# A change to a kernel

A Trainium2 kernel in Tile. Each change is traced through the code before it is run; then its result is given, and at the end why.

## The inputs

From the reference program:

~~~python
kernel_name = 'mk_decoder_preln_d2_seqx_r8_4de48b'
~~~

The reference program's inputs, by name, type and shape:

~~~text
x: float32 [64, 64, 256]
ctx_512: float32 [64, 64, 64]
L0_attn_norm_scale: float32 [256]
L0_attn_in_proj_w: float32 [256, 1284]
L0_attn_conv_weight: float32 [4, 512]
L0_attn_conv_bias: float32 [512]
L0_attn_A_log: float32 [4]
L0_attn_dt_bias: float32 [4]
L0_attn_D: float32 [512]
L0_attn_out_proj_w: float32 [512, 256]
L0_xattn_Wq: float32 [2048, 256]
L0_xattn_w_kc_q: float32 [16, 128, 192]
L0_xattn_w_kc_kv: float32 [16, 128, 64]
L0_xattn_W_qr: float32 [16, 192, 64]
L0_xattn_W_kr: float32 [16, 64, 64]
L0_xattn_Wo: float32 [256, 2048]
L0_ffn_Wr: float32 [256, 7]
L0_ffn_br: float32 [7]
L0_ffn_gate_bias: float32 [7]
L0_ffn_Wup: float32 [7, 256, 256]
L0_ffn_bup: float32 [7, 256]
L0_ffn_Wgate: float32 [7, 256, 256]
L0_ffn_bgate: float32 [7, 256]
L0_ffn_Wdown: float32 [7, 256, 256]
L0_ffn_bdown: float32 [7, 256]
L0_ffn_Wsu: float32 [256, 256]
L0_ffn_bsu: float32 [256]
L0_ffn_Wsg: float32 [256, 256]
L0_ffn_bsg: float32 [256]
L0_ffn_Wsd: float32 [256, 256]
L0_ffn_bsd: float32 [256]
L1_attn_time_decay: float32 [256]
L1_attn_time_first: float32 [256]
L1_attn_time_mix_key: float32 [1, 1, 256]
L1_attn_time_mix_value: float32 [1, 1, 256]
L1_attn_time_mix_receptance: float32 [1, 1, 256]
L1_attn_Wk: float32 [256, 256]
L1_attn_Wv: float32 [256, 256]
L1_attn_Wr: float32 [256, 256]
L1_attn_Wo: float32 [256, 256]
L1_ffn_gate_w: float32 [64, 256]
L1_ffn_mask_up_w: float32 [8, 256, 8]
L1_ffn_gate_proj_w: float32 [8, 176, 256]
L1_ffn_up_proj_w: float32 [8, 176, 256]
L1_ffn_down_proj_w: float32 [8, 256, 176]
L1_ffn_inv_map: int32 [8, 8]
~~~

## The kernel

This version passes the check below. Parts that the changes do not touch are left out, as marked.

~~~python
import concourse.bass as bass
import concourse.tile as tile
from concourse import mybir
F32 = mybir.dt.float32
I32 = mybir.dt.int32
AF = mybir.ActivationFunctionType
ALU = mybir.AluOpType
AX = mybir.AxisListType
PSUM = bass.MemoryType.PSUM
P = 128
D = 256
TB = 512
NT = TB // P
S = 64
NB = TB // S
HB = NB // 2
HT = TB // 2
# ... lines 18 to 20 left out
NBLK = 8
# ... lines 22 to 26 left out
ET = 256
SLOTS = NBLK * TB
ET_PER_E = NBLK * TB // ET
# ... lines 30 to 33 left out
def bc(ap, axis, n):
    ap = ap.unsqueeze(axis)
    shape = list(ap.shape)
    shape[axis] = n
    return ap.to_broadcast(shape)
class Engine:
    def __init__(self, plan, name, engine):
        self.plan, self.name, self.real = plan, name, engine
# ... lines 42 to 49 left out
class Plan:
    ROOM, SOON, LAST = "room", "soon", 1000
# ... lines 52 to 58 left out
        self.use, self.rings, self.marks = {}, {}, {}
        self.banks, self.bank_of, self.first_at = [], {}, {}
        self.table, self.now, self.end, self.end_dma = None, 0.0, 0.0, 0.0
# ... lines 62 to 92 left out
    def enter(self, engine, op, a, kw):
# ... lines 94 to 126 left out
        end = start + t + (170 if engine == "tensor" else 0)
        if "dma" in op:
            n = min(self.columns(x) * int(x.shape[0]) for x in aps)
            self.moved = max(self.moved, end) + 4 * n / 260
            end = self.moved + 2000
        self.use[name] = [r for r in self.use[name] if not (lo <= r[0] and r[1] <= hi)] + [[lo, hi, end, end, engine]]
# ... lines 133 to 141 left out
    def mark(self, *key):
        self.marks[key] = max(self.end, self.end_dma, self.now)
    def take(self):
        return self.banks.pop(0)[1]
    def give(self, *tiles):
        for t in tiles:
            self.banks.append((max(max(u[2], u[3]) for u in self.use[t.name]), self.bank_of.pop(t.name)))
        self.banks.sort()
    def spawn(self, stream, at=0.0, rank=None, n=0):
        self.count += 1
        self.queue.append((max(at, self.start), self.rank if rank is None else rank, self.count, stream, n))
# ... lines 153 to 157 left out
    def begin(self, item):
        at, rank, count, stream, n = item
        if n:
            at = max(at, self.banks[n - 1][0])
        return max(at, self.free.get(self.first_at.get(self.place(stream)), 0.0)), rank, count
    def play(self, streams, fillers=()):
        self.queue, self.held, self.count, self.start = [], [], 0, min(self.free.values())
# ... lines 165 to 170 left out
        while self.held or any(id(x[3]) not in waiting for x in self.queue):
            ready = [x for x in self.queue if x[4] <= len(self.banks)]
            if not ready:
                raise RuntimeError(f"streams wait for {[(h[1], h[4]) for h in self.held][:8]}")
# ... lines 175 to 195 left out
class Net:
    def __init__(self, tc, io):
        self.tc, self.io = tc, io
        self.nc = self.plan = Plan(tc.nc)
        self.give = self.plan.give
        self.wpools = {}
    def pool(self, name, side, bufs=1):
        return self.tc.alloc_tile_pool(name=name, bufs=bufs, side=side, reuse_waits="tile")
    def load(self, out, in_):
        self.nc.sync.dma_start(out, in_)
    def setup(self):
        nc, io = self.nc, self.io
        self.cp = self.tc.alloc_tile_pool(name="const", bufs=1, side="left")
# ... lines 209 to 211 left out
        self.ident = self.cp.tile([P, P], F32, name="ident")
# ... lines 213 to 224 left out
    def mm(self, shape, name):
        i = self.plan.take()
        t = self.pp.tile(shape, F32, tag=f"bank{i}", bufs=1, name=name)
        self.plan.bank_of[t.name] = i
        return t
    def open_psum(self, n):
        self.plan.banks = [(0.0, i) for i in range(n)]
        self.pp = self.tc.alloc_tile_pool(name="psum", bufs=1, space=PSUM, reuse_waits="tile")
# ... lines 233 to 246 left out
    def neg_mean_times(self, wk, mv, rs, tag="ln_nm"):
# ... lines 248 to 256 left out
        ps = self.mm([P, 2, HT], name)
# ... lines 258 to 261 left out
    def add_to_x(self, n, ps):
        self.nc.vector.tensor_add(self.x[:, n], self.x[:, n], ps)
    def w_ssm(self, side):
        nc, io = self.nc, self.io
        wp = self.pool("w_ssm", side)
# ... lines 267 to 269 left out
        vec = wp.tile([P, 26], F32, name="ssm_vec")
# ... lines 271 to 294 left out
        def t(n):
            return wk.tile(list(raw.shape), F32, tag="sp_" + n, bufs=1, name="sp_" + n)
# ... lines 297 to 311 left out
    def ssm_front(self, wk, w, n, f):
        nc, te, v, gp = self.nc, self.nc.tensor, self.nc.vector, self.nc.gpsimd
        mark, spawn = self.plan.mark, self.plan.spawn
        n0 = 2 * n
# ... lines 316 to 333 left out
        ps = self.turned(h, "sf_hT_ps")
# ... lines 335 to 337 left out
        hT = wk.tile([P, 2, HT], F32, tag="sf_hT", bufs=1, name="sf_hT")
# ... lines 339 to 368 left out
        def gate(q):
            yield [1]
            pg = proj(q * P, (q + 1) * P)
# ... lines 372 to 398 left out
            bct = f["bc"] = wk.tile([P, 2, HT], F32, tag="sf_bc", bufs=2, name="sf_bc")
# ... lines 400 to 410 left out
    def after(*marks):
        return [m for m in marks if isinstance(m, int) or m[1] >= 0]
    def ssm_tile(self, wk, w, n, t, f):
        nc, te, v, gp = self.nc, self.nc.tensor, self.nc.vector, self.nc.gpsimd
        tok = slice(t * P, (t + 1) * P)
# ... lines 416 to 448 left out
        py = self.mm([P, 4, P], "py")
# ... lines 450 to 467 left out
        wp = self.pool("w_xattn", side)
# ... lines 469 to 482 left out
        nc, te, io = self.nc, self.nc.tensor, self.io
# ... lines 484 to 502 left out
        py = self.mm([96, 2, 4, S], "xp_py")
# ... lines 504 to 532 left out
    def xattn_front(self, wk, w, n, f):
        nc, te, v, gp = self.nc, self.nc.tensor, self.nc.vector, self.nc.gpsimd
        mark = self.plan.mark
# ... lines 536 to 555 left out
        ps = self.mm([P, HB, P], "kvT_ps")
# ... lines 557 to 566 left out
        ps = self.turned(h, "xn_hT_ps")
        yield
        hT = wk.tile([P, 2, HT], F32, tag="xn_hT", bufs=1, name="xn_hT")
# ... lines 570 to 588 left out
    def xattn_tile(self, wk, w, n, t, f):
        nc, te, v, gp = self.nc, self.nc.tensor, self.nc.vector, self.nc.gpsimd
        yield self.after(("q", n, 0), ("q", n, 1), ("att", n - 1, t))
        p = wk.tile([P, 16, S], F32, tag="p", bufs=2, name="p")
        mx = wk.tile([P, 16], F32, tag="mx", bufs=2, name="mx")
        for g in range(2):
            yield [1]
            hs = slice(8 * g, 8 * g + 8)
            sc = self.mm([P, 8, S], "sc")
# ... lines 598 to 643 left out
    def w_moe(self, side):
        wp = self.pool("w_moe", side)
        nc, io = self.nc, self.io
# ... lines 647 to 652 left out
        w["before"] = wp.tile([P, P], F32, name="moe_before")
# ... lines 654 to 664 left out
        w["at"] = wp.tile([P, NBLK, 2, NT], F32, name="moe_at")
# ... lines 666 to 682 left out
    def moe_front(self, wk, w, b):
        nc, te, v, gp = self.nc, self.nc.tensor, self.nc.vector, self.nc.gpsimd
        def t(n, s, bufs=1):
            return wk.tile(s, F32, tag="mr_" + n, bufs=bufs, name="mr_" + n)
# ... lines 687 to 694 left out
        hT = wk.tile([P, 2, TB], F32, tag="mr_hT", bufs=1, name="mr_hT")
        for c in range(2):
            yield [1]
            ps = self.mm([P, TB], "hT_ps")
            for i in range(NT):
                te.transpose(ps[:, i * P:(i + 1) * P], ha[0][:, i, c * P:(c + 1) * P], self.ident)
            yield
            (v.tensor_copy if c else nc.scalar.copy)(hT[:, c], ps)
            self.give(ps)
        yield
        self.load(self.hTd[b], hT)
        self.plan.mark("rows", b)
        nc.scalar.copy(ha[1][:, :, 0:D], ha[0][:, :, 0:D])
        yield [1]
        pl = self.mm([P, NT, 7], "pl")
        for i in range(NT):
            for c in range(2):
                te.matmul(pl[:, i], hT[:, c, i * P:(i + 1) * P], w["r"][:, c], start=c == 0, stop=c == 1)
        yield
        gate, bg, eq, s1 = t("gate", [P, NT, 7]), t("bg", [P, NT, 7]), t("eq", [P, NT, 7]), t("s1", [P, NT])
        oh = w["oh"][:, b]
        v.tensor_add(gate, pl, bc(w["br"], 1, NT))
        self.give(pl)
        v.tensor_add(bg, gate, bc(w["gb"], 1, NT))
        for k in range(2):
            v.tensor_reduce(s1, bg, AX.X, ALU.max)
            v.tensor_tensor(eq, bg, bc(s1, 2, 7), ALU.is_equal)
            v.tensor_mul(eq, eq, bc(w["rank"], 1, NT))
            v.tensor_reduce(s1, eq, AX.X, ALU.max)
            v.tensor_tensor(oh[:, k], eq, bc(s1, 2, 7), ALU.is_equal)
            if k == 0:
                v.scalar_tensor_tensor(bg, oh[:, 0], -3e38, bg, ALU.mult, ALU.add)
        yield
        both, run = t("both", [P, NT, 7]), w["run"][b % 2]
        v.tensor_add(both, oh[:, 0], oh[:, 1])
        v.tensor_copy(run[:, 0], w["total"])
        for i in range(NT):
            v.tensor_add(run[:, i + 1], run[:, i], both[:, i])
        w["total"] = run[:, NT]
        yield
        sel, g2, mx, s2 = t("sel", [P, 2, NT, 7]), t("g2", [P, 2, NT]), t("mx", [P, NT]), t("s2", [P, NT])
        v.tensor_mul(sel, oh, bc(gate, 1, 2))
        v.tensor_reduce(g2, sel, AX.X, ALU.add)
        v.tensor_tensor(mx, g2[:, 0], g2[:, 1], ALU.max)
        v.tensor_sub(g2, g2, bc(mx, 1, 2))
# ... lines 740 to 744 left out
        te.matmul(rk, w["before"], both, start=True, stop=False)
        te.matmul(rk, w["ones"], run[:, 0:NT], start=False, stop=True)
        yield
        slot = t("slot", [P, NT, 7])
        v.tensor_add(slot, rk, bc(w["slot"], 1, NT))
        self.give(rk)
        v.tensor_mul(sel, oh, bc(slot, 1, 2))
        at = w["at"][:, b]
        v.tensor_reduce(at, sel, AX.X, ALU.add)
        v.tensor_copy(w["slots"][:, b], at)
        v.tensor_add(s2, g2[:, 0], g2[:, 1])
        v.reciprocal(s2, s2)
        for k in range(2):
            v.tensor_mul(ha[k][:, :, D:D + 1].rearrange("p n o -> p (n o)"), g2[:, k], s2)
# ... lines 759 to 765 stand in the diff
        yield [("x", NBLK - 1)]
        for k in range(i * 8 * P, ROWS, 16 * P):
            self.load(w["hs"][k:k + 8 * P].rearrange("(p i) d -> p i d", i=8), bc(w["zero"], 1, 8))
            yield
        self.plan.mark("zeros", i)
    def moe_row(self, w, at, row):
        self.nc.gpsimd.memset(w["gap"], 0.0)
        s = self.nc.gpsimd.indirect_dma_start(w["hs"], bass.IndirectOffsetOnAxis(at, 0), row, None).ins
        self.tc.declare_no_dep(s, group="moe_rows", reason="slots differ")
        self.tc.add_to_no_dep_group("moe_rows", s)
        w["scatters"].append(s)
    def moe_tables(self, wk, w):
        nc, v = self.nc, self.nc.vector
        def t(n, s):
            return wk.tile(s, F32, tag="mt_" + n, bufs=1, name="mt_" + n)
        cnt = self.mm([P, 7], "cnt")
        nc.tensor.matmul(cnt, w["ones"], w["total"], start=True, stop=True)
        gt, n, end = t("gt", [P, 7, ET_PER_E]), t("n", [P, 7]), t("end", [P, 7])
        v.tensor_tensor(gt, bc(cnt, 2, ET_PER_E), bc(w["thr"], 1, 7), ALU.is_gt)
        self.give(cnt)
        v.tensor_reduce(n, gt, AX.X, ALU.add)
        v.tensor_tensor_scan(end, w["ones"][:, 0:7], n, 0.0, ALU.mult, ALU.add)
        past, st, tab = t("past", [1, MAXT, 7]), t("st", [1, MAXT]), t("tab", [1, 2, MAXT])
        v.tensor_tensor(past, bc(end[0:1], 1, MAXT), bc(w["num"], 2, 7), ALU.is_le)
        v.tensor_reduce(tab[:, 0], past, AX.X, ALU.add)
        v.tensor_mul(past, past, bc(n[0:1], 1, MAXT))
        v.tensor_reduce(st, past, AX.X, ALU.add)
        v.tensor_sub(st, w["num"], st)
        v.tensor_scalar(st, st, float(ET), None, ALU.mult)
        v.scalar_tensor_tensor(tab[:, 1], tab[:, 0], float(SLOTS), st, ALU.mult, ALU.add)
        w["tab"] = wk.tile([1, 2, MAXT], I32, tag="mt_int", bufs=1, name="mt_int")
        v.tensor_copy(w["tab"], tab)
        off, of, left = t("off", [P, 7]), t("of", [P, NBLK * 2 * NT, 7]), t("left", [P, NBLK * 2 * NT])
        v.tensor_sub(off, end, n)
        v.scalar_tensor_tensor(off, off, float(ET), w["slot"], ALU.mult, ALU.subtract)
        v.tensor_mul(of, w["oh"].rearrange("p b k t e -> p (b k t) e"), bc(off, 1, NBLK * 2 * NT))
        v.tensor_reduce(left, of, AX.X, ALU.add)
        v.tensor_add(left, left, w["at"].rearrange("p b k t -> p (b k t)"))
        v.tensor_copy(self.left.rearrange("p b k t -> p (b k t)"), left)
    def moe_mat(self, m, k):
        return m[:, k * 2 * D:(k + 1) * 2 * D].rearrange("p (c n) -> p c n", c=2)
    def moe_tile(self, wk, w, j):
        nc, te, v = self.nc, self.nc.tensor, self.nc.vector
        yield self.after(("tables", 0), ("tile", j - 6))
# ... lines 810 to 817 left out
        b = wk.tile([P, D], F32, tag="bias", bufs=6, name="bias")
        nc.sync.dma_start(m, self.io["moe_pack"][bass.ds(e, 1)].rearrange("o p n -> p (o n)"))
        nc.sync.dma_start(b, w["bias"][bass.ds(e, 1)].rearrange("o n -> (o n)").partition_broadcast(P))
        yield self.after(("made", j - 3), 1)
        ps = self.mm([P, 2, ET], "ht_ps")
        for c in range(2):
            for i in range(2):
                te.transpose(ps[:, c, i * P:(i + 1) * P], h[:, i, c * P:(c + 1) * P], self.ident)
        yield
        self.plan.mark("begun", j)
        hT = wk.tile([P, 2, ET], F32, tag="htT", bufs=3, name="htT")
        v.tensor_copy(hT, ps)
        self.give(ps)
        yield [1]
        ps = yield from self.expert(wk, m, hT, 3, False)
        y = wk.tile([P, 2, D], F32, tag="y", bufs=3, name="y")
        v.tensor_add(y, ps, bc(b, 1, 2))
        self.give(ps)
        yield
        for i in range(2):
            nc.scalar.activation(y[:, i], y[:, i], AF.Copy, scale=h[:, i, D:D + 1])
        self.plan.mark("made", j)
        yield
        nc.gpsimd.dma_start(self.ys[j * ET:(j + 1) * ET].rearrange("(i p) d -> p i d", p=P), y)
        self.plan.mark("tile", j)
# ... lines 843 to 854 stand in the diff
        for i in range(2):
            nc.scalar.activation(uT[:, i], pu[:, i], AF.Identity, bias=vec[:, i:i + 1])
        self.give(pu)
        yield room
# ... lines 859 to 865 stand in the diff
            nc.scalar.activation(gT[:, i], pg[:, i], AF.Silu, bias=vec[:, 2 + i:3 + i])
        self.give(pg)
        yield
        nc.vector.tensor_mul(gT, gT, uT)
        yield room
# ... lines 871 to 877 stand in the diff
        if m is not None:
            yield [Plan.ROOM]
            if ("begun", 0) in self.plan.marks:
                return
            self.shared_left.remove(n)
        yield self.after(("rows", n // 2), ("shared", n - 2))
        b = wk.tile([P, 2, 2, HT], F32, tag="hT", bufs=2, name="sh_hT")
# ... lines 885 to 891 stand in the diff
    def moe_phase(self, wk, w):
        self.ys = self.tc.dram_tile([MAXT * ET, D], F32, name="moe_ys")
        pack = wk.tile([P, PACK], F32, tag="shared", bufs=1, name="moe_shared")
        self.load(pack, self.io["moe_pack"][7])
        def tables():
            yield self.after(("route", NBLK - 1), 1)
            self.moe_tables(wk, w)
            self.plan.mark("tables", 0)
        self.shared_left = list(range(NH))
        with self.tc.manual_schedule():
# ... lines 902 to 913 stand in the diff
    def w_wkv(self, side):
        nc, io = self.nc, self.io
        wp = self.pool("w_wkv", side)
        w = dict(pool=wp)
        for n in "kvro":
            w[n] = wp.tile([P, 2, D], F32, name="wkv_" + n)
            self.load(w[n], io["L1_attn_W" + n].rearrange("(c p) n -> p c n", p=P))
        vec = wp.tile([P, 10], F32, name="wkv_vec")
        self.load(vec, io["wkv_vec"])
        w["td"], w["tf"], w["m"] = vec[:, 0:2], vec[:, 2:4], vec[:, 4:10].rearrange("p (j c) -> p j c", j=3)
        nc.scalar.activation(w["td"], w["td"], AF.Exp)
        nc.vector.tensor_scalar(w["td"], w["td"], -1.0, None, ALU.mult)
# ... lines 926 to 931 left out
    def wkv_padded(self, wk, n, fill, bufs=1):
# ... lines 933 to 935 left out
    def wkv_plain(self, wk, n, bufs=1):
        t = wk.tile([P, 2, HB * S], F32, tag="wk_" + n, bufs=bufs, name="wk_" + n)
        return t, t.rearrange("p c (b s) -> p (c b) s", s=S)
    def wkv_front(self, wk, w, n, f):
        nc, te, v, gp = self.nc, self.nc.tensor, self.nc.vector, self.nc.gpsimd
        n0 = 2 * n
        yield self.after(("collect", n), ("scan", n - 2), ("mixed", n - 1), ("ffn", n0 - WKV_LEAD))
        self.plan.mark("wkv", n)
        yield from self.norm(wk, n0, 2, "wn", f)
        rs, nm = f["rs"], f["nm"]
        h = self.normed(wk, n0, 2, rs, nm, "wk_h")
        yield [1]
        ps = self.turned(h, "wk_hT")
# ... lines 949 to 951 left out
        nc.scalar.copy(cur, ps.rearrange("p c (b s) -> p (c b) s", s=S))
        self.give(ps)
        yield
        _, d = self.wkv_plain(wk, "d")
        gp.tensor_sub(d, cur, prv)
        yield
        def mixed(j):
            t, tv = self.wkv_plain(wk, "mix", 2)
            for c in range(2):
                q = slice(c * HB, (c + 1) * HB)
                v.scalar_tensor_tensor(tv[:, q], d[:, q], w["m"][:, j, c:c + 1], prv[:, q], ALU.mult, ALU.add)
# ... lines 963 to 977 left out
        nc.scalar.copy(kp[:, :, 1:], seq(pk))
# ... lines 979 to 982 left out
        _, vs = self.wkv_plain(wk, "v", 2)
# ... lines 984 to 992 left out
    def wkv_scan(self, wk, w, n, f):
        nc, te, v, gp = self.nc, self.nc.tensor, self.nc.vector, self.nc.gpsimd
        n0 = 2 * n
        yield self.after(("mixed", n), ("scan", n - 1))
        NQ = 2 * HB
# ... lines 998 to 1001 left out
        mx = wk.tile([P, NQ, S + 1], F32, tag="wk_mx", bufs=1, name="wk_mx")
# ... lines 1003 to 1006 left out
        _, e1 = self.wkv_plain(wk, "e1")
        _, e2 = self.wkv_plain(wk, "e2")
# ... lines 1009 to 1032 left out
        dn = den[:, :, :S]
# ... lines 1034 to 1045 left out
        o, ov = self.wkv_plain(wk, "o")
# ... lines 1047 to 1057 left out
        nc, io = self.nc, self.io
        wp = self.pool("w_gqa", side)
# ... lines 1060 to 1076 left out
        nc, te, v, gp = self.nc, self.nc.tensor, self.nc.vector, self.nc.gpsimd
# ... lines 1078 to 1098 left out
    def gqa_turned(self, wk, qa, tag):
        yield [1]
        pq = self.mm([P, 4, P], "pq")
        for g in range(4):
            self.nc.tensor.transpose(pq[:, g], qa[:, g].rearrange("p k c -> p (k c)"), self.ident)
        yield
        qT = wk.tile([P, 4, P], F32, tag=tag, bufs=2, name=tag)
        self.nc.scalar.copy(qT, pq)
# ... lines 1107 to 1109 left out
    def gqa_tile(self, wk, w, n, f):
        nc, te, v, gp = self.nc, self.nc.tensor, self.nc.vector, self.nc.gpsimd
        t = n % NT
        yield self.after(("keys", n // NT), ("scan", n // 2), ("gqa", n - 2), ("ffn", n - GQA_LEAD))
        r_ = {}
        yield from self.norm(wk, n, 1, "gn", r_)
# ... lines 1116 to 1118 left out
        for g in range(4):
            gp.tensor_scalar(qa[:, g, :, 0:16].rearrange("p k (j d) -> p k j d", j=2), xg[:, g], r_["rs"], r_["nm"], ALU.mult, ALU.add)
        qT = yield from self.gqa_turned(wk, qa, "qT")
        sc = [self.mm([P, 4, 2, S], "sc") for _ in range(4)]
        for g in range(4):
            for k in range(4):
                r = slice(32 * k, 32 * k + 32)
                for j in range(2):
                    te.matmul(sc[k][j * S:(j + 1) * S, g], qT[r, g, j * S:(j + 1) * S], f["kb"][r, 2 * t + j], start=True, stop=True)
        yield
        for k in range(4):
            v.tensor_reduce(qa[:, :, k, 16:18], sc[k], AX.X, ALU.max, negate=True)
        self.give(*sc)
        qT = yield from self.gqa_turned(wk, qa, "qT2")
        ps = [self.mm([P, 2, 4, S], "st") for _ in range(4)]
        for j in range(2):
            for k in range(4):
                r = slice(32 * k, 32 * k + 32)
# ... lines 1137 to 1154 left out
        for g in range(4):
            te.transpose(po[:, g].rearrange("p k d -> p (k d)"), oT[:, g], self.ident)
        yield
        rc = wk.tile([P, 4, 8], F32, tag="rc", bufs=2, name="rc")
        v.reciprocal(rc, po[:, :, :, 8])
        at = wk.tile([P, D], F32, tag="at", bufs=2, name="at")
        v.tensor_mul(at.rearrange("p (k g d) -> p g k d", k=8, g=4), po[:, :, :, 0:8], bc(rc, 3, 8))
        self.give(po)
        yield
        gp.tensor_add(self.x[:, n], self.x[:, n], at)
        self.plan.mark("gqa", n)
    def w_ffn(self, side):
        nc, io = self.nc, self.io
# ... lines 1168 to 1187 stand in the diff
        v.tensor_scalar(w["at"], w["at"], row, None, ALU.is_equal)
        return w
    def load_ffn(self, w):
# ... lines 1191 to 1214 stand in the diff
        nc, te, v, gp = self.nc, self.nc.tensor, self.nc.vector, self.nc.gpsimd
        def t(n, s, bufs=1, tag=None):
            return wk.tile(s, F32, tag="fr_" + (tag or n), bufs=bufs, name="fr_" + n)
        group, f["n0"] = i, n0
        yield self.after(("gqa", n0 + nt - 1), ("gqa", n0 + nt - 2), ("routed", i - 1), ("ffn", self.before(i)), ("masks", 0)) + [("shared", n) for n in self.shared_left]
        yield from self.norm(wk, n0, nt, "fn", f)
        rs, nm = f["rs"], f["nm"]
        h = wk.tile([P, nt, D], F32, tag="fr_h", bufs=1, name="fr_h")
        for i in range(nt):
            gp.tensor_scalar(h[:, i], self.x[:, n0 + i], rs[:, i:i + 1], nm[:, i:i + 1], ALU.mult, ALU.add)
        yield
        hT = f["hT"] = wk.tile([P, 2, nt * P], F32, tag="hT", bufs=2, name="hT")
        for c in range(2):
            yield [1]
            ps = self.mm([P, nt * P], "hT_ps")
            for i in range(nt):
                te.transpose(ps[:, i * P:(i + 1) * P], h[:, i, c * P:(c + 1) * P], self.ident)
            yield
            (v.tensor_copy if c else nc.scalar.copy)(hT[:, c], ps)
            self.give(ps)
        yield [1]
        pl = self.mm([P, nt, S], "pl")
        for i in range(nt):
            for c in range(2):
                te.matmul(pl[:, i], hT[:, c, i * P:(i + 1) * P], w["r"][:, c], start=c == 0, stop=c == 1)
        yield
        s1, sc = t("s1", [P, nt]), t("sc", [P, nt, S], tag="A")
        v.tensor_reduce(s1, pl, AX.X, ALU.max)
        v.tensor_sub(sc, pl, bc(s1, 2, S))
        self.give(pl)
        yield
        nc.scalar.activation(sc, sc, AF.Exp)
        yield
        v.tensor_reduce(s1, sc, AX.X, ALU.add)
        v.reciprocal(s1, s1)
        v.tensor_mul(sc, sc, bc(s1, 2, S))
        yield
        m8, rest = t("m8", [P, nt, 8]), t("rest", [P, nt, S], tag="B")
        for i in range(nt):
            v.max(m8[:, i], sc[:, i])
            v.match_replace(rest[:, i], m8[:, i], sc[:, i], 0.0)
        v.tensor_sub(sc, sc, rest)
        yield [1]
        pt = self.mm([S, nt * P], "weT_ps")
        for i in range(nt):
            te.transpose(pt[:, i * P:(i + 1) * P], sc[:, i], self.ident)
        yield
        weT = t("weT", [S, nt * P])
        nc.scalar.copy(weT, pt)
        self.give(pt)
        yield [1]
        pf = self.mm([P, nt, S], "pf")
        for i in range(nt):
            te.matmul(pf[:, i], weT[:, i * P:(i + 1) * P], w["at"], start=True, stop=True)
        yield
# ... lines 1270 to 1277 stand in the diff
        v.tensor_reduce(mx, fl, AX.X, ALU.max)
        v.tensor_sub(fl, fl, bc(mx, 2, 8))
        yield
        nc.scalar.activation(fl, fl, AF.Exp)
# ... lines 1282 to 1353 stand in the diff
            for i in range(2):
                self.moe_collect(n // 2, k, 2 * (n % 2) + i)
                yield [Plan.SOON]
        self.plan.mark("collect", n)
    GROUPS = [(0, 2), (2, 2)] + [(n, NT) for n in range(NT, NBLK * NT, NT)]
    def before(self, i):
        return sum(self.GROUPS[i - 2]) - 1 if i > 1 else -1
    def layer1(self, wk, w_wkv, w_gqa, w_ffn):
        streams = [(0, x) for x in self.moe_rest(wk)] + [(1, x) for x in [self.load_ffn(w_ffn), self.prep_ffn(wk, w_ffn)]]
        fs = [{} for _ in range(NH + NBLK)]
        streams += [(n, self.collect(n)) for n in range(NH)]
        for n in range(NH):
            streams += [(n, self.wkv_front(wk, w_wkv, n, fs[n])), (n, self.wkv_scan(wk, w_wkv, n, fs[n]))]
        for b in range(NBLK):
            g = fs[NH + b]
            streams.append((2 * b, self.gqa_front(wk, w_gqa, b, g)))
            streams += [(2 * b + t // 2, self.gqa_tile(wk, w_gqa, NT * b + t, g)) for t in range(NT)]
# ... lines 1371 to 1377 stand in the diff
        streams = [(0, self.load_rest_of_x())] + [(0, self.prep_xattn(wk, w_xattn, g)) for g in range(4)]
        for n in range(NH):
            f, g = {}, {}
            streams.append((0, self.ssm_front(wk, w_ssm, n, f)))
            streams += [(0, self.ssm_tile(wk, w_ssm, n, t, f)) for t in range(2)]
            streams.append((0, self.xattn_front(wk, w_xattn, n, g)))
            streams += [(0, self.xattn_tile(wk, w_xattn, n, t, g)) for t in range(2)]
        streams += [(0, self.moe_front(wk, w_moe, b)) for b in range(NBLK - 1)] + [(0, self.moe_zeros(w_moe, i)) for i in range(2)]
        with self.tc.manual_schedule():
            self.plan.play(streams)
    def run(self):
        self.setup()
        self.ov = self.io["out"].rearrange("b s d -> (b s) d").rearrange("(n p) d -> p n d", p=P)
        w_ssm = self.w_ssm("right")
        self.plan.mark("x", 0)
# ... lines 1393 to 1395 left out
        wk = self.pool("work0", "right")
        self.layer0(wk, w_ssm, w_xattn, w_moe)
        for p in (wk, w_xattn["pool"], w_ssm["pool"], self.pp):
# ... lines 1399 to 1401 left out
        wk = self.pool("work1", "left")
        self.moe_phase(wk, w_moe)
        for p in (wk, w_moe["pool"], self.pp):
            p.release()
        w_ffn = self.w_ffn("left")
        self.open_psum(7)
        wk = self.pool("work2", "left")
        self.layer1(wk, w_wkv, w_gqa, w_ffn)
        for p in (wk, w_ffn["pool"], w_gqa["pool"], w_wkv["pool"], self.pp):
            p.release()
        self.cp.release()
def host_layout(inputs):
    import numpy as np
    a = {k: np.ascontiguousarray(np.asarray(v)) for k, v in inputs.items()}
    g = {}
    for k in ("x", "ctx_512", "L0_attn_in_proj_w", "L0_attn_dt_bias", "L0_attn_A_log", "L0_attn_out_proj_w", "L0_xattn_Wq",
              "L0_xattn_w_kc_kv", "L0_ffn_Wr", "L0_ffn_br", "L0_ffn_gate_bias", "L0_ffn_bdown", "L0_ffn_bsd",
              "L1_attn_Wk", "L1_attn_Wv", "L1_attn_Wr", "L1_attn_Wo", "L1_ffn_inv_map"):
        g[k] = a[k]
    def cols(*vs):
        return np.ascontiguousarray(np.concatenate([v.reshape(-1, P) for v in vs]).T)
    g["ssm_vec"] = cols(a["L0_attn_norm_scale"], a["L0_attn_conv_weight"], a["L0_attn_conv_bias"], a["L0_attn_D"])
    pack = [np.concatenate([a["L0_ffn_W" + n], a["L0_ffn_Ws" + n[0]][None]]).reshape(8, 2, P, D).transpose(0, 2, 1, 3).reshape(8, P, 2 * D)
            for n in ("up", "gate", "down")]
    pack += [np.concatenate([a["L0_ffn_b" + n], a["L0_ffn_bs" + n[0]][None]]).reshape(8, 2, P).transpose(0, 2, 1) for n in ("up", "gate")]
    g["moe_pack"] = np.concatenate(pack, 2)
    g["wkv_vec"] = cols(a["L1_attn_time_decay"], a["L1_attn_time_first"], a["L1_attn_time_mix_key"],
                        a["L1_attn_time_mix_value"], a["L1_attn_time_mix_receptance"])
    g["xa_kcqT"] = a["L0_xattn_w_kc_q"].transpose(2, 0, 1)
    g["xa_qrT"] = a["L0_xattn_W_qr"].transpose(2, 0, 1)
# ... lines 1432 to 1444 stand in the diff
    g["c_ident"] = np.eye(P, dtype=f32)
    g["c_U"] = (i[:, None] % S <= i[None, :S]).astype(f32)
    g["c_L"] = (same & (i[:, None] > i[None])).astype(f32)
    inv = (f32(1) / f32(10000.0) ** (np.arange(0, S, 2, dtype=f32) / f32(S))).astype(f32)
    fr = np.arange(S, dtype=f32)[:, None] * inv[None]
    sin, cos = np.repeat(np.sin(fr), 2, -1), np.repeat(np.cos(fr), 2, -1)
    sin[:, :S // 2] = -sin[:, :S // 2]
    g["c_cos"], g["c_sin"] = np.tile(cos, (2, 1)), np.tile(sin, (2, 1))
    g["c_rank"] = np.arange(7, 0, -1).astype(f32)
    g["c_slot"] = (SLOTS * np.arange(7)).astype(f32)
    g["c_thr"] = (ET * np.arange(ET_PER_E)).astype(f32)
    g["c_num"] = np.arange(MAXT).astype(f32)
# ... lines 1457 to 1462 stand in the diff
    import concourse.bacc as bacc
    from concourse.bass_utils import run_bass_kernel_spmd
    nc = bacc.Bacc("TRN2", target_bir_lowering=False, num_devices=1)
    arrays, io = {}, {}
    for name, a in host_layout(inputs).items():
        arrays[f"in_{name}_dram"] = a
        io[name] = nc.dram_tensor(f"in_{name}_dram", a.shape, mybir.dt.from_np(a.dtype), kind="ExternalInput").ap()
    io["out"] = nc.dram_tensor("out_0_dram", (64, S, D), F32, kind="ExternalOutput").ap()
    with tile.TileContext(nc) as tc:
        Net(tc, io).run()
    r = run_bass_kernel_spmd(nc, [arrays], core_ids=[0])
    return r.results[0]["out_0_dram"]
~~~

## The check

Each version is built for the chip and then run in the instruction-level simulator with its race detector on. The run must end, and the outputs must be finite and agree with the reference within bounds. A version can fail by a data race, a semaphore race, a deadlock, NaN or inf, wrong values, a read of memory that it has not written, or a refusal by the build. The simulator fills memory that was never written with NaN and refuses most reads of bytes that still belong to an earlier tile. Tile gives a tile its slot at its first write; tiles of one tag take their slots in the order in which the code first writes them, while other ready work may be reordered; a deadlock over slots is found when the kernel is built. The race detector takes semaphore waits and drains, with what follows from them, as order. Queue order serves between TensorE's matmuls and transposes, except in the row-tile case below; on another engine it does not order a compute instruction's write after an earlier compute instruction's read, whatever the distance. It also counts as data races, when nothing orders them, two engines on one PSUM bank and 32-partition quadrant, reads included; two matmuls from different row tiles of one tiling mode into one bank and quadrant; and two Pool instructions in which different Q7 cores both read or both write the same 16 partitions, the cores being counted from each operand's start partition. A wait on an engine's compute instruction covers its earlier compute instructions. Most reads of SBUF or PSUM bytes last written under another tensor's name are refused, padding included.

## Change 1, to the kernel above

~~~diff
--- before.py
+++ after.py
@@ -759,7 +759,7 @@
         yield [("zeros", 0), ("zeros", 1)]
         for k in range(2):
             for i in range(NT):
-                yield
+                yield [Plan.SOON]
                 self.moe_row(w, w["slots"][:, b, k, i:i + 1], ha[k][:, i])
         self.plan.mark("route", b)
     def moe_zeros(self, w, i):
@@ -843,12 +843,12 @@
     def expert(self, wk, m, hT, bufs, fills, mats=None, vec=None, uT=None, tag="gT"):
         nc, te = self.nc, self.nc.tensor
         room = [Plan.ROOM, 1] if fills else [1]
-        mats = mats or [self.moe_mat(m, k) for k in range(3)]
+        mats = mats or [[self.moe_mat(m, k)[:, c] for c in range(2)] for k in range(3)]
         vec = m[:, 6 * D:6 * D + 4] if vec is None else vec
         pu = self.mm([P, 2, ET], "u_ps")
         for i in range(2):
             for c in range(2):
-                te.matmul(pu[:, i], mats[0][:, c, i * P:(i + 1) * P], hT[:, c], start=c == 0, stop=c == 1)
+                te.matmul(pu[:, i], mats[0][c][:, i * P:(i + 1) * P], hT[:, c], start=c == 0, stop=c == 1)
         yield
         if uT is None:
             uT = wk.tile([P, 2, ET], F32, tag="uT", bufs=bufs, name="uT")
@@ -859,7 +859,7 @@
         pg = self.mm([P, 2, ET], "g_ps")
         for i in range(2):
             for c in range(2):
-                te.matmul(pg[:, i], mats[1][:, c, i * P:(i + 1) * P], uT[:, c], start=c == 0, stop=c == 1)
+                te.matmul(pg[:, i], mats[1][c][:, i * P:(i + 1) * P], uT[:, c], start=c == 0, stop=c == 1)
         yield
         gT = wk.tile([P, 2, ET], F32, tag=tag, bufs=bufs, name="gT")
         for i in range(2):
@@ -871,7 +871,7 @@
         ps = self.mm([P, 2, D], "d_ps")
         for i in range(2):
             for c in range(2):
-                te.matmul(ps[:, i], gT[:, c, i * P:(i + 1) * P], mats[2][:, c], start=c == 0, stop=c == 1)
+                te.matmul(ps[:, i], gT[:, c, i * P:(i + 1) * P], mats[2][c], start=c == 0, stop=c == 1)
         yield
         return ps
     def shared(self, wk, n, m, mats=None, vec=None):
@@ -885,7 +885,7 @@
         hT, uT = b[:, 0], b[:, 1]
         self.load(hT, self.hTd[n // 2][:, :, (n % 2) * HT:(n % 2 + 1) * HT])
         yield [Plan.ROOM, 1]
-        ps = yield from self.expert(wk, m, hT, 3, True, mats, vec, uT, "aT")
+        ps = yield from self.expert(wk, m, hT, 4, True, mats, vec, uT, "aT")
         self.nc.vector.tensor_add(self.x[:, 2 * n:2 * n + 2], self.x[:, 2 * n:2 * n + 2], ps)
         self.give(ps)
         self.plan.mark("shared", n)
@@ -902,12 +902,13 @@
             self.plan.play([(0, self.moe_front(wk, w, NBLK - 1)), (0, tables())] + [(0, self.moe_tile(wk, w, j)) for j in range(MAXT)],
                            [self.shared(wk, n, pack) for n in range(8)])
     def moe_rest(self, wk):
-        ug = wk.tile([P, 4 * D], F32, tag="a", bufs=2, name="sh_ug")
-        self.load(ug, self.io["moe_pack"][7][:, 0:4 * D])
-        dn = wk.tile([P, 2 * D + 4], F32, tag="a", bufs=2, name="sh_d")
-        self.load(dn, self.io["moe_pack"][7][:, 4 * D:])
-        mats = [m.rearrange("p (c n) -> p c n", c=2) for m in (ug[:, 0:2 * D], ug[:, 2 * D:4 * D], dn[:, 0:2 * D])]
-        return [self.shared(wk, n, None, mats, dn[:, 2 * D:]) for n in self.shared_left]
+        two = []
+        for i in range(2):
+            m = wk.tile([P, 3 * D + 4], F32, tag="sc", bufs=2, name=f"sh_w{i}")
+            self.load(m[:, 0:3 * D + 4 * i], self.io["moe_pack"][7][:, 3 * D * i:3 * D * (i + 1) + 4 * i])
+            two.append(m)
+        mats = [[two[i // 3][:, i % 3 * D:(i % 3 + 1) * D] for i in (2 * k, 2 * k + 1)] for k in range(3)]
+        return [self.shared(wk, n, None, mats, two[1][:, 3 * D:]) for n in self.shared_left]
     def moe_collect(self, b, k, i):
         self.nc.gpsimd.indirect_dma_start(self.x[:, b * NT + i], None, self.ys, bass.IndirectOffsetOnAxis(self.left[:, b, k, i:i + 1], 0),
                                           compute_op=ALU.add)
@@ -1168,20 +1169,18 @@
         wp = self.pool("w_ffn", side)
         w = dict(pool=wp)
         w["r"] = wp.tile([P, 2, S], F32, name="ffn_r")
-        w["gu"] = wp.tile([P, 8, 2, 352], F32, name="ffn_gu")
+        w["gu"] = wp.tile([P, 2, 2, 11, P], F32, name="ffn_gu")
         w["d"] = wp.tile([P, 11, D], F32, name="ffn_d")
-        w["mgu"] = wp.tile([P, 2, 352], F32, name="ffn_mgu")
-        w["soft"] = wp.tile([P, NT, 4, 32], F32, name="ffn_soft")
-        nc.gpsimd.memset(w["soft"], 0.0)
-        idx = wp.tile([S, 4, 2, 8], I32, name="ffn_idx")
-        for q in range(2):
-            self.load(idx[:, :, q], io["L1_ffn_inv_map"][4 * q:4 * q + 4].partition_broadcast(S))
+        w["mgu"] = wp.tile([P, 11, P], F32, name="ffn_mgu")
+        self.scd = self.tc.dram_tile([8, NBLK * TB], F32, name="ffn_scd")
+        idx = wp.tile([S, 8, 8], I32, name="ffn_idx")
+        self.load(idx, io["L1_ffn_inv_map"].partition_broadcast(S))
         w["at"] = wp.tile([S, S], F32, name="ffn_at")
         neg = wp.tile([S, S], F32, name="ffn_neg")
         row = wp.tile([S, 1], F32, name="ffn_row")
         self.load(row, io["c_row"])
         v = nc.vector
-        v.tensor_copy(w["at"], idx.rearrange("p i q s -> p (i q s)"))
+        v.tensor_copy(w["at"], idx.rearrange("p g s -> p (g s)"))
         v.tensor_scalar(neg, w["at"], 0.0, float(S), ALU.is_lt, ALU.mult)
         v.tensor_add(w["at"], w["at"], neg)
         v.tensor_scalar(w["at"], w["at"], 0.0, S - 1.0, ALU.max, ALU.min)
@@ -1191,24 +1190,29 @@
         io = self.io
         self.load(w["r"], io["ffn_rT"].rearrange("(c p) e -> p c e", p=P))
         yield
-        for g in range(8):
-            self.load(w["gu"][:, g], io["ffn_guT"][g].rearrange("(c p) n -> p c n", p=P))
-            yield
+        for c in range(2):
+            for j in range(2):
+                self.load(w["gu"][:, c, j], io["ffn_guT"][c * P:(c + 1) * P, j])
+                yield
         self.load(w["d"], io["ffn_dT"].rearrange("(c p) n -> p c n", p=P))
         self.plan.mark("loads", 0)
     def prep_ffn(self, wk, w):
         yield [("loads", 0)]
-        for q in range(2):
-            mu = wk.tile([P, 4, 2, P], F32, tag="fr_h", bufs=1, name="ffn_mu")
-            self.load(mu, self.io["ffn_mu"].rearrange("g (c p) n -> p g c n", p=P)[:, 4 * q:4 * q + 4])
-            for i in range(4):
-                yield [Plan.ROOM, 1] if i == 0 else [Plan.ROOM]
-                if i == 0:
-                    ps = self.mm([P, 352], "mgu_ps")
-                for c in range(2):
-                    self.nc.tensor.matmul(ps, mu[:, i, c], w["gu"][:, 4 * q + i, c], start=i + c == 0, stop=i + c == 4)
+        both = wk.tile([P, 4 * P], F32, tag="fr_h", bufs=1, name="ffn_mu")
+        mu, own = both[:, 0:P].rearrange("p (c n) -> p c n", c=2), both[:, P:].rearrange("p (i n) -> p i n", i=3)
+        self.load(mu, self.io["ffn_mu"].rearrange("(c p) n -> p c n", p=P))
+        self.load(own, self.io["c_own"])
+        for k0, k1 in ((0, 4), (4, 8), (8, 11)):
+            yield [Plan.ROOM, 1]
+            ps = self.mm([P, 4, P], "mgu_ps")
+            for c in range(2):
+                for j in range(2):
+                    self.nc.tensor.matmul(ps[j * S:(j + 1) * S, 0:k1 - k0], mu[:, c], w["gu"][:, c, j, k0:k1], start=c == 0, stop=c == 1)
             yield
-            self.nc.vector.tensor_copy(w["mgu"][:, q], ps)
+            for i, (a, b) in enumerate(((0, 5), (5, 10), (10, 11))):
+                a, b = max(a, k0), min(b, k1)
+                if a < b:
+                    self.nc.vector.tensor_mul(w["mgu"][:, a:b], ps[:, a - k0:b - k0], bc(own[:, i], 1, b - a))
             self.give(ps)
         self.plan.mark("masks", 0)
     def ffn_front(self, wk, w, i, n0, nt, f):
@@ -1270,8 +1274,7 @@
         fl, z = t("fl", [P, nt * 8, 8], tag="A"), t("z", [P, nt * 8, 8], tag="B")
         v.tensor_copy(fl.rearrange("p (n g) s -> p n (g s)", g=8), pf)
         self.give(pf)
-        sca, mx = t("sca", [P, nt * 8], 2), t("mx", [P, nt * 8])
-        f["sca"] = sca
+        sca, mx = t("sca", [P, nt * 8]), t("mx", [P, nt * 8])
         v.tensor_reduce(sca, fl, AX.X, ALU.add)
         v.tensor_scalar(z, fl, 0.0, -1e9, ALU.is_equal, ALU.mult)
         v.tensor_add(fl, fl, z)
@@ -1282,72 +1285,99 @@
         yield
         v.tensor_reduce(mx, fl, AX.X, ALU.add)
         v.reciprocal(mx, mx)
-        soft = w["soft"][:, 0:nt].rearrange("p n i k -> p (n i) k")
-        v.tensor_mul(soft[:, :, 0:16].rearrange("p m (q s) -> p m q s", q=2), fl.rearrange("p (m q) s -> p m q s", q=2),
-                     bc(mx.rearrange("p (m q) -> p m q", q=2), 3, 8))
-        yield
+        soft = t("soft", [P, nt, 2, 8, 8])
+        for j in range(2):
+            v.tensor_mul(soft[:, :, j], fl.rearrange("p (n g) s -> p n g s", g=8), bc(mx.rearrange("p (n g) -> p n g", g=8), 3, 8))
+        yield
+        yield [1]
+        psc = self.mm([nt * 8, P], "scaT_ps")
+        te.transpose(psc, sca, self.ident)
+        yield
+        scaT = t("scaT", [nt * 8, P])
+        nc.scalar.copy(scaT, psc)
+        self.give(psc)
+        yield
+        for i in range(nt):
+            self.load(self.scd[:, (n0 + i) * P:(n0 + i + 1) * P], scaT[8 * i:8 * i + 8])
+        self.plan.mark("weights", group)
         yield [1]
         pm = self.mm([P, nt * P], "smT_ps")
         for i in range(nt):
-            te.transpose(pm[:, i * P:(i + 1) * P], w["soft"][:, i].rearrange("p i k -> p (i k)"), self.ident)
+            te.transpose(pm[:, i * P:(i + 1) * P], soft[:, i].rearrange("p j g s -> p (j g s)"), self.ident)
         yield
         smT = f["smT"] = t("smT", [P, nt * P], 2)
         nc.scalar.copy(smT, pm)
         self.give(pm)
         self.plan.mark("routed", group)
-    def ffn_tile(self, wk, w, group, n, f):
+    SETS = [(0, 5), (1, 6), (2, 7), (3, 8), (4, 9), (10,)]
+    def ffn_half(self, wk, w, group, h, f):
         nc, te, v = self.nc, self.nc.tensor, self.nc.vector
-        yield self.after(("routed", group), ("ffn", n - 2))
-        t = n - f["n0"]
-        tok = slice(t * P, (t + 1) * P)
-        room = [Plan.ROOM]
-        a = wk.tile([P, 8, 176], F32, tag="a", bufs=2, name="a")
-        al = a.rearrange("p g n -> p (g n)")
-        for q in range(2):
-            pg = []
-            for j in range(4):
-                yield [Plan.ROOM, 1] + self.after(("held", n - 1))
-                ps = self.mm([P, 352], "gu_ps")
-                pg.append(ps)
-                if 4 * q + j == 7:
-                    self.plan.mark("held", n)
-                for c in range(2):
-                    te.matmul(ps, f["hT"][:, c, tok], w["gu"][:, 4 * q + j, c], start=c == 0, stop=False)
-            for j in range(4):
-                r = slice(32 * j, 32 * j + 32)
-                te.matmul(pg[j], f["smT"][r, tok], w["mgu"][r, q], start=False, stop=True)
-            yield
-            for j in range(4):
-                nc.scalar.activation(a[:, 4 * q + j], pg[j][:, 0:176], AF.Silu)
-            yield
-            for j in range(4):
-                e, k = 4 * q + j, t * 8 + 2 * j + q
-                v.scalar_tensor_tensor(a[:, e], a[:, e], f["sca"][:, k:k + 1], pg[j][:, 176:352], ALU.mult, ALU.mult)
-            self.give(*pg)
-        aT = []
-        yield self.after(("summed", n - 1))
-        for k0, k1 in ((0, 4), (4, 8), (8, 11)):
-            yield [Plan.ROOM, Plan.SOON, 1]
-            pa = self.mm([P, 4, P], "aT_ps")
-            for k in range(k0, k1):
-                te.transpose(pa[:, k - k0], al[:, k * P:(k + 1) * P], self.ident)
-            b = wk.tile([P, 4, P], F32, tag="aT", bufs=3, name="aT")
-            aT.append((k0, k1, pa, b))
-        yield
-        for k0, k1, pa, b in aT:
-            (v.tensor_copy if k0 == 4 else nc.scalar.copy)(b[:, 0:k1 - k0], pa[:, 0:k1 - k0])
-            self.give(pa)
-        yield [Plan.ROOM]
-        acc = self.pp.tile([P, D], F32, tag="acc", bufs=1, name="acc")
-        for k0, k1, _, b in aT:
-            for k in range(k0, k1):
-                te.matmul(acc, b[:, k - k0], w["d"][:, k], start=k == 0, stop=k == 10)
-        yield
-        self.add_to_x(n, acc)
-        self.plan.mark("summed", n)
-        yield
-        self.plan.mark("ffn", n)
-        self.load(self.ov[:, n], self.x[:, n])
+        yield self.after(("weights", group), ("ffn", 2 * h - 4))
+        sc = wk.tile([P, 3, HT], F32, tag="sc", bufs=2, name="ffn_sc")
+        tok = slice(h * HT, (h + 1) * HT)
+        for g in range(8):
+            self.load(sc[32 * (g % 4):32 * (g % 4) + 32, g // 4], self.scd[g, tok].partition_broadcast(32))
+        yield
+        for g in range(8):
+            self.load(sc[16 * g:16 * g + 16, 2], self.scd[g, tok].partition_broadcast(16))
+        self.plan.mark("spread", h)
+        yield self.after(("routed", group), ("queued", h - 1))
+        t = 2 * h - f["n0"]
+        tok = slice(t * P, (t + 2) * P)
+        for s in range(3):
+            sets, pg = self.SETS[2 * s:2 * s + 2], []
+            for ks in sets:
+                for j in range(2):
+                    yield [Plan.ROOM, 1]
+                    ps = self.mm([P, 2, HT], "gu_ps")
+                    pg.append(ps)
+                    for i, k in enumerate(ks):
+                        for c in range(2):
+                            te.matmul(ps[:, i], w["gu"][:, c, j, k], f["hT"][:, c, tok], start=i + c == 0, stop=False)
+            for i in range(2):
+                for j in range(2):
+                    for q in range(2):
+                        ks = sets[i ^ q]
+                        if len(ks) > q:
+                            r = slice(64 * j + 32 * q, 64 * j + 32 * q + 32) if len(ks) == 2 else slice(64 * j, 64 * j + 64)
+                            te.matmul(pg[2 * (i ^ q) + j][:, q], w["mgu"][r, ks[q]], f["smT"][r, tok], start=False, stop=True)
+            self.plan.spawn(self.ffn_gate(wk, w, h, 3 * h + s, sets, pg, sc), self.plan.end)
+        self.plan.mark("queued", h)
+    def ffn_gate(self, wk, w, h, m, sets, pg, sc):
+        nc, v = self.nc, self.nc.vector
+        yield self.after(("gated", m - 1), ("down", m - 2))
+        aT = [wk.tile([P, 2, HT], F32, tag="aT", bufs=4, name="aT") for _ in sets]
+        for i, ks in enumerate(sets):
+            nc.scalar.activation(aT[i][:, 0:len(ks)], pg[2 * i][:, 0:len(ks)], AF.Silu)
+        self.plan.mark("gated", m)
+        yield
+        for i, ks in enumerate(sets):
+            v.tensor_mul(aT[i][:, 0:len(ks)], aT[i][:, 0:len(ks)], pg[2 * i + 1][:, 0:len(ks)])
+        self.give(*pg)
+        yield
+        for i, ks in enumerate(sets):
+            (nc.gpsimd if i else v).tensor_mul(aT[i][:, 0:len(ks)], aT[i][:, 0:len(ks)], sc[:, 0:2] if len(ks) == 2 else sc[:, 2:3])
+        yield [Plan.ROOM] + self.after(("down", m - 1), *[("summed", h - 1)] * (m % 3 == 0))
+        yield from self.ffn_down(w, h, m, sets, aT)
+    def ffn_down(self, w, h, m, sets, aT):
+        te = self.nc.tensor
+        if m % 3 == 0:
+            self.acc = self.pp.tile([P, 2, D], F32, tag="acc", bufs=1, name="acc")
+        acc = self.acc
+        for t in range(2):
+            for ks, a in zip(sets, aT):
+                for i, k in enumerate(ks):
+                    te.matmul(acc[:, t], a[:, i, t * P:(t + 1) * P], w["d"][:, k], start=k + t == 0, stop=k == 10)
+        self.plan.mark("down", m)
+        if m % 3 < 2:
+            return
+        yield
+        self.nc.vector.tensor_add(self.x[:, 2 * h:2 * h + 2], self.x[:, 2 * h:2 * h + 2], acc)
+        self.plan.mark("summed", h)
+        yield
+        for n in (2 * h, 2 * h + 1):
+            self.plan.mark("ffn", n)
+        self.load(self.ov[:, 2 * h:2 * h + 2], self.x[:, 2 * h:2 * h + 2])
     def collect(self, n):
         yield self.after(("wkv", n - 4), ("collect", n - 1), ("shared", n))
         for k in range(2):
@@ -1371,7 +1401,7 @@
         for i, (n0, nt) in enumerate(self.GROUPS):
             f = {}
             streams.append((n0 // 2, self.ffn_front(wk, w_ffn, i, n0, nt, f)))
-            streams += [(n // 2, self.ffn_tile(wk, w_ffn, i, n, f)) for n in range(n0, n0 + nt)]
+            streams += [(h, self.ffn_half(wk, w_ffn, i, h, f)) for h in range(n0 // 2, (n0 + nt) // 2)]
         with self.tc.manual_schedule():
             self.plan.play(streams)
     def layer0(self, wk, w_ssm, w_xattn, w_moe):
@@ -1432,13 +1462,11 @@
     g["xa_krT"] = a["L0_xattn_W_kr"].transpose(2, 0, 1)
     g["xa_WoT"] = a["L0_xattn_Wo"].T
     g["ffn_rT"] = a["L1_ffn_gate_w"].T
-    g["ffn_guT"] = np.concatenate([a["L1_ffn_gate_proj_w"], a["L1_ffn_up_proj_w"]], 1).transpose(0, 2, 1)
-    g["ffn_dT"] = a["L1_ffn_down_proj_w"].transpose(0, 2, 1).reshape(8 * 176, D)
-    mu = np.zeros((8, D, P), np.float32)
-    for j in range(8):
-        at = 32 * (j % 4) + 8 * (j // 4)
-        mu[j, :, at:at + 8] = a["L1_ffn_mask_up_w"][j]
-    g["ffn_mu"] = mu
+    at = [176 * (4 * (k // 5) + p // 32) + 32 * (k % 5) + p % 32 for k in range(10) for p in range(P)]
+    at += [176 * (p // 16) + 160 + p % 16 for p in range(P)]
+    g["ffn_guT"] = np.stack([a["L1_ffn_" + n + "_proj_w"].reshape(8 * 176, D)[at].T.reshape(D, 11, P) for n in ("gate", "up")], 1)
+    g["ffn_dT"] = a["L1_ffn_down_proj_w"].transpose(0, 2, 1).reshape(8 * 176, D)[at]
+    g["ffn_mu"] = a["L1_ffn_mask_up_w"].transpose(1, 0, 2).reshape(D, S)
     i = np.arange(P)
     same = (i[:, None] // S) == (i[None] // S)
     f32 = np.float32
@@ -1457,6 +1485,8 @@
     g["c_before"] = (i[:, None] < i[None]).astype(f32)
     k = np.arange(P) % 32
     g["c_kvmask"] = np.stack([(k // 8 == j) | (k == 16 + j) for j in range(2)], 1).astype(f32)
+    r = np.arange(P)[:, None] % S // 8
+    g["c_own"] = np.stack([i[None] // 32 == r, 4 + i[None] // 32 == r, i[None] // 16 == r], 1).astype(f32)
     g["c_row"] = np.arange(S, dtype=f32)[:, None]
     return {n: np.ascontiguousarray(v) for n, v in g.items()}
 def kernel(**inputs):
~~~

### Trace

1. The diff, hunk by hunk.
   - `moe_front`: the yield before each scatter becomes `[Plan.SOON]`.
   - `expert`: `mats` become lists of two column blocks. `shared` uses tag "aT" with 4 bufs.
   - `moe_rest`: two [P, 772] tiles under tag "sc" replace tag "a".
   - `w_ffn`, `load_ffn`, `prep_ffn`: `gu` is [P,2,2,11,P], `mgu` is [P,11,P], a DRAM tile `scd` is new, and masks come from `c_own`.
   - `ffn_front`: `soft` is duplicated for j, `sca` is transposed and stored to `scd`, and "weights" is marked.
   - `ffn_tile` becomes `ffn_half`, `ffn_gate` and `ffn_down`, with four banks per round and an `acc` of [P,2,D].
   - `host_layout`: columns are permuted by `at`; `ffn_mu` is flattened and `c_own` added.

2. Are the shared weights cut correctly? Tile 0 takes pack columns 0:768 and tile 1 takes 768:1540, which is 772 columns. `two[i // 3][:, i % 3 * D:...]` gives up0, up1, gate0 from tile 0 and gate1, down0, down1 from tile 1. `two[1][:, 3 * D:]` is the four bias columns. Every byte read is loaded. The "sc" slots return to `ffn_half` only after "weights", whose front lists `("shared", n) for n in self.shared_left`; no cycle shows.

3. Does the permutation agree with the masks? Block k<5, column p, is expert p//32. Blocks 5 to 9 are expert 4+p//32, and block 10 is expert p//16. `c_own` holds exactly those three tests against row%64//8. `both[:, 0:P]` is 2×64 and the rest 3×128, 512 columns in all. `ps[j * S:(j + 1) * S, 0:k1 - k0]` fills both 64-partition halves, and each start clears only its own quadrants. Copies (0,4), (4,5), (5,8), (8,10), (10,11) fill all 11 blocks of `mgu`. `gu` is 256×2×11×128 on the host, so each load is [128,11,128]. The down weights use the same `at`. The values agree.

4. Is `sc` written before use? `scaT` has rows 8i+g, and `scd[:, ...]` takes eight rows per tile. Planes 0 and 1 receive four 32-partition broadcasts each, and plane 2 receives eight 16-partition ones. All 128 partitions are covered, matching experts p//32, 4+p//32 and p//16. `dram_tile` is a tracked tile, and its read is behind `("weights", group)`. `soft` is fully written by j = 0 and 1, so its transpose reads no unwritten byte.

5. Space: `gu` stays at 22528 bytes. `mgu` adds 2816, old `soft` removes 2048 and the new one adds 2048; "a" removes 11264, "sc" adds 6208, "aT" adds 2048, `scaT` adds 512, and single-buffered `sca` removes 128. The net is about 192 bytes in that phase. The phase before gains 2048 bytes for "aT"; its total cannot be formed from the printed lines.

6. Do slots or banks lock? A gate holds two "aT" slots of four and waits for `("down", m - 2)`. Gates ask for no bank, so a half that holds three banks and needs a fourth gets it once the previous gate gives four back. `("queued", h - 1)` lets only one half collect at a time. `acc` has its own bank, and its reuse waits for `("summed", h - 1)`. This closes.

7. Accumulation in `acc`: the only start is k=0, t=0. It clears the whole bank's bits, so t=1's first write overwrites. The Trainium skill's PSUM page describes just this idiom for groups on disjoint columns. `ps[:, i]` with `start=i + c == 0` works likewise.

8. Operands: `gpsimd.tensor_mul` takes `aT` and `sc`, both SBUF. The vector multiply reads one PSUM input. Both are legal.

9. Now the mask matmuls. The removed code ran `te.matmul(pg[j], f["smT"][r, tok], ...)`: row tile 32j went only to its own bank pg[j]. The new code writes `pg[2 * (i ^ q) + j][:, q]` with `r = slice(64 * j + 32 * q, ...)`. For s=0, sets (0,5) and (1,6), the order is:
   - i=0: bank 0 rows 0-31; bank 2 rows 32-63; bank 1 rows 64-95; bank 3 rows 96-127.
   - i=1: bank 2 rows 0-31; bank 0 rows 32-63; bank 3 rows 64-95; bank 1 rows 96-127.

   So bank 0 takes a 32-row matmul from row tile 0 and later one from row tile 32, both with M=128, over all four quadrants. Disjoint columns do not help, since the conflict is by bank and quadrant.

10. Does anything order the two? Between them stand bank 2, 1, 3 and bank 2 again, all 32-row matmuls. The first and fifth share row tile 0, and the second and sixth share row tile 32, but neither link joins the first to the sixth. No semaphore wait or yield lies within the loop, and no full-array matmul separates the two rounds. The xor spaces the pair four instructions apart and plausibly keeps them from overlapping in time; the tensor engine page also says matmuls start and complete in program order. Against that, the Trainium skill's PSUM page quotes that different row tiles may not access one bank at the same time and that software must synchronize them. The check does not take queue order across row tiles of one tiling mode into one bank and quadrant. Tile gives two TensorE instructions queue order only.

11. Middle trip s=1, sets (2,7) and (3,8), repeats the pattern. At s=2, sets (4,9) and (10,), bank 0 gets rows 0-31 and then rows 32-63, with a 64-row matmul over rows 0-63 between, so that round may be milder. The pair with no such matmul between occurs in each half's first two rounds.

12. The values, coverage, slots and operands hold. What remains is two different row tiles of the 32-row mode writing one bank and quadrant with only queue order between them. It recurs on every schedule, since the loop fixes the order. The doubt is whether the spacing of a whole round is accepted as order. The forecast is a data race in PSUM at the mask matmuls of the first `ffn_half`.

Verdict before the run: it fails with a data race (chance of passing: 36 in 100).

### Result

The version failed with a data race.

~~~text
PsumBankConflict: PSUM bank conflict (core 0): PE WRITE(gu_ps_11384) and the earlier PE WRITE(gu_ps_11384) both use PSUM bank 3, partitions 0-31, and nothing orders them: the earlier instruction is PE instruction #3978 and engine PE is only synchronized with PE instructions through #3962. PSUM collision: two Tensor Engine matmuls from different row tiles (stationary operands at SBUF partitions 32 and 0, tiling mode 32x128) write the same PSUM bank quadrant (partitions 0-127 and 0-127) without ordering. The PE array runs different row tiles of one tiling mode concurrently; on trn2 this is NRT error 1004 (PSUM_COLLISION) at 4 or more fp32 columns per matmul and silently wrong sums at 1-2 columns.
Prior Instruction I-11405 :  PE Matmult out=[dt.float32@gu_ps_11384_set+256:[[512, 128], [1, 256]]] in=[dt.float32@fr_smT_11189_set+8192:[[256, 32], [1, 256]], dt.float32@ffn_mgu_9978_set+45824:[[1408, 32], [1, 128]]] start_tensor_calc=False stop_tensor_calc=True tile_size=(32, 128) tile_position=(32, 0) 
Current Instruction I-11408 :  PE Matmult out=[dt.float32@gu_ps_11384_set:[[512, 128], [1, 256]]] in=[dt.float32@fr_smT_11189_set:[[256, 32], [1, 256]], dt.float32@ffn_mgu_9978_set+128:[[1408, 32], [1, 128]]] start_tensor_calc=False stop_tensor_calc=True tile_size=(32, 128) tile_position=(0, 0) 
~~~

## Trying a fix

Step 9 found this. I-11405 is block 6 (offset 45824 = 32·1408 + 6·128), row tile 32; I-11408 is block 1, row tile 0. Both write `pg[2]`, here PSUM bank 3. Each bank needs one row tile; `c_own` zeroes the other half's rows, so 64-row operands preserve the sums.

~~~diff
--- before.py
+++ after.py
@@ -1340,5 +1340,5 @@
                         ks = sets[i ^ q]
                         if len(ks) > q:
-                            r = slice(64 * j + 32 * q, 64 * j + 32 * q + 32) if len(ks) == 2 else slice(64 * j, 64 * j + 64)
+                            r = slice(64 * j, 64 * j + 64)
                             te.matmul(pg[2 * (i ^ q) + j][:, q], w["mgu"][r, ks[q]], f["smT"][r, tok], start=False, stop=True)
             self.plan.spawn(self.ffn_gate(wk, w, h, 3 * h + s, sets, pg, sc), self.plan.end)
~~~

Every mask matmul of a bank now starts at partition 64j, and j also fixes the bank's parity, so no bank meets two row tiles in any of the three rounds. The added 32 rows of `mgu` are written zeros and `smT` is finite there, so values hold. No tile or bank count changes. The remaining risk is a fault later in the run, in the gates, the down sums or the stores, which the race hid. Chance of passing: 84 in 100.

The patched version stopped with an error in the simulator.

~~~text
RuntimeError: I-11408: start=False matmul into gu_ps_11384 outside an open accumulation group in that PSUM bank (none started, already stopped, or the data belongs to another group): missing start=True?
~~~

### A second try, on top of the first

The race is gone, and a second fault that it hid now shows at the same matmul. I-11408 is block 1's mask matmul, with i=1, j=0, q=0, into `pg[2]`. That bank holds one group: its only start is `i + c == 0`, and blocks 1 and 6 share it. Block 6's mask matmul, I-11405, comes first, at i=0 and q=1, and its `stop=True` closes the group; block 1 then arrives with `start=False`. The stop belongs on the bank's last matmul. Set `i ^ q` is visited at i=0 and again at i=1, and the single set `(10,)` only at i=1, so `stop=i == 1` marks it. `ffn_down` slips likewise: t=0 stops at k=10 before t=1 adds blocks 4, 9 and 10, so the stop belongs to k=10 with t=1.

~~~diff
--- before.py
+++ after.py
@@ -1341,5 +1341,5 @@
                         if len(ks) > q:
                             r = slice(64 * j, 64 * j + 64)
-                            te.matmul(pg[2 * (i ^ q) + j][:, q], w["mgu"][r, ks[q]], f["smT"][r, tok], start=False, stop=True)
+                            te.matmul(pg[2 * (i ^ q) + j][:, q], w["mgu"][r, ks[q]], f["smT"][r, tok], start=False, stop=i == 1)
             self.plan.spawn(self.ffn_gate(wk, w, h, 3 * h + s, sets, pg, sc), self.plan.end)
         self.plan.mark("queued", h)
@@ -1368,5 +1368,5 @@
             for ks, a in zip(sets, aT):
                 for i, k in enumerate(ks):
-                    te.matmul(acc[:, t], a[:, i, t * P:(t + 1) * P], w["d"][:, k], start=k + t == 0, stop=k == 10)
+                    te.matmul(acc[:, t], a[:, i, t * P:(t + 1) * P], w["d"][:, k], start=k + t == 0, stop=k + t == 11)
         self.plan.mark("down", m)
         if m % 3 < 2:
~~~

Each of the four banks of a round now has one start and one stop, at its first and last matmul. In `acc`, k + t reaches 11 only for k=10, t=1, which is the last of the 22 matmuls, so both halves stay in one open group. Operands, counts and slots are unchanged. What remains is a fault in the gate products, the spread weights or the stores, none of which had run when the simulator stopped. Chance of passing: 85 in 100.

The patched version passed the check.

The run shows only that the check is met; the patched version was not run on a chip. Single-row-tile banks cure the race, giving up 32-row mask tiles for 64-row ones. The `acc` stop edit was not tested alone. "Each bank needs one row tile" overstates: a semaphore wait between the two would also order them. "None of which had run" is unsupported: the `sc` loads precede these matmuls in `ffn_half`.

## Why change 1 failed

Different row tiles of one tiling mode may not write one PSUM bank and quadrant at the same time: the Trainium skill's PSUM page says so, and Tile leaves two TensorE instructions in queue order only. Before the change, `pg[j]` gave each row tile its own bank.

The second fault is one of the simulator: here each matmul with `start=False` needs an accumulation group still open in its bank, as the message puts it, so the stop belongs on the bank's last matmul. By the PSUM page, `last_mm` has no observable effect on trn2, so there the moved stops change nothing.

The PSUM page measures error 1004 for a row-tile collision, so the hazard is real on trn2. Whether these two overlap in time there was not run.

The trace in hindsight. Steps 9 and 10 decided it: they find two 32-row tiles writing one bank with nothing but queue order between them.

Step 10 is false in "four instructions apart": the bank 0 pair, first and sixth, is five apart with four between. It also followed a later pair than the one reported. The round's second and fifth mask matmuls, both into `pg[2]`, meet first, three apart with two between.

Step 11's "milder" was a guess about the 64-row matmul between; the message does not settle it.

Step 7 is right about the starts but overlooks the stops. The masks' `stop=True` closed a bank's group before its last matmul, which the second run refused; `stop=k == 10` has the same slip in `acc`, where the patched version mends it too. Step 12's "What remains" leaves out the same stops.

The first result settles step 12's doubt: the spacing does not count as order.

To carry over. When row-tiled matmuls are regrouped over PSUM banks, list each matmul's row tile, bank, start and stop in issue order. A bank and quadrant written from two row tiles of one mode needs a real wait or an explicit drain between them, since other matmuls of that mode in between are not order; and where one start serves a bank, the simulator wants the stop on that bank's last matmul.
